# A change to a kernel

A Trainium2 kernel in raw Bass. Each change is traced through the code before it is run; then its result is given, and at the end why.

## The inputs

From the reference program:

~~~python
kernel_name = 'mk_perceiver_d1_seqx_r4_1b18ce'
~~~

The reference program's inputs, by name, type and shape:

~~~text
x: float32 [16, 64, 256]
ctx_1024: float32 [16, 1601, 256]
L0_xattn_Wq: float32 [256, 256]
L0_xattn_bq: float32 [256]
L0_xattn_Wk: float32 [256, 256]
L0_xattn_bk: float32 [256]
L0_xattn_Wv: float32 [256, 256]
L0_xattn_bv: float32 [256]
L0_xattn_Wo: float32 [256, 256]
L0_xattn_bo: float32 [256]
L0_attn_W_in: float32 [1160, 256]
L0_attn_W_conv: float32 [512, 1, 4]
L0_attn_b_conv: float32 [512]
L0_attn_A_log: float32 [8, 64, 64]
L0_attn_D: float32 [8, 64]
L0_attn_dt_bias: float32 [8]
L0_attn_norm_w: float32 [512]
L0_attn_W_out: float32 [256, 512]
L0_ffn_Ws1: float32 [256, 1024]
L0_ffn_bs1: float32 [1024]
L0_ffn_Ws2: float32 [512, 256]
L0_ffn_bs2: float32 [256]
L0_ffn_We1: float32 [12, 256, 1536]
L0_ffn_be1: float32 [12, 1536]
L0_ffn_We2: float32 [12, 768, 256]
L0_ffn_be2: float32 [12, 256]
L0_ffn_Wr: float32 [256, 12]
L0_ffn_br: float32 [12]
~~~

## The kernel

This version passes the check below. Parts that the changes do not touch are left out, as marked.

~~~python
from contextlib import ExitStack
import numpy as np
import concourse.bass as bass
from concourse import mybir
F32 = mybir.dt.float32
F32R = mybir.dt.float32r
BF16 = mybir.dt.bfloat16
U32 = mybir.dt.uint32
ALU = mybir.AluOpType
ACT = mybir.ActivationFunctionType
AX_X = mybir.AxisListType.X
P = 128
NB, L, D = 16, 64, 256
TOK = NB * L
TT = TOK // P
KD = D // P
LN_EPS = 1e-5
S = 1601
# ... lines 19 to 26 left out
KCH = [(s0, min(KW, S - s0)) for s0 in range(0, S, KW)]
S_FIRST = len(KCH) // 2 * KW
NK = KD * len(KCH)
SLOTS = 5
SLOT = [k for _ in range(4) for k in range(4)] + [k for _ in range(2) for k in range(5)]
SUM_LAG = 2
# ... lines 33 to 44 left out
class Chain:
    def __init__(self, eng, sem):
        self.eng, self.sem, self.n = eng, sem, 0
    def did(self, ins):
        self.n += 1
        ins.then_inc(self.sem, 1)
        return self.n
    def wait(self):
        self.eng.wait_ge(self.sem, self.n)
    def link(self, ins):
        self.did(ins)
        self.wait()
def load_context(sp, d, a, n, par, h):
    s0, s1 = ((0, S_FIRST), (S_FIRST, S))[h]
    sp.dma_start(a["ctxT"][par][:, :, s0:s1], d["ctxT"][n].rearrange("(c p) s -> p c s", p=P)[:, :, s0:s1])\
      .then_inc(a["ctx_loaded"][par][h], 16)
def load_weights(sp, d, sb, a, m, ssm_loaded, slots_cleared):
    sp.dma_start(a["wq"][:, :, :], d["wq"].rearrange("(c p) n -> p c n", p=P)).then_inc(a["q_loaded"], 16)
    sp.dma_start(a["bq"][:, :], d["bq"]).then_inc(a["q_loaded"], 16)
    sp.dma_start(a["wk"][:, :, :], d["wk"].rearrange("(c p) n -> p c n", p=P)).then_inc(a["loaded"], 16)
    load_context(sp, d, a, 0, 0, 0)
    for name in ("wv", "wo"):
        sp.dma_start(a[name][:, :, :], d[name].rearrange("(c p) n -> p c n", p=P)).then_inc(a["loaded"], 16)
    sp.dma_start(a["bk"][:, :], d["bk"]).then_inc(a["loaded"], 16)
    sp.dma_start(a["bv"][:, :], d["bv"].partition_broadcast(P)).then_inc(a["loaded"], 16)
# ... lines 70 to 74 left out
    sp.dma_start(d["x_slots"].rearrange("(t p) d -> p t d", p=P),
                 sb["zeros"][:, :].unsqueeze(1).broadcast_to([P, RTILES, D])).then_inc(slots_cleared, 16)
def load_inputs(nc, d, sb):
    with ExitStack() as ctx:
# ... lines 79 to 83 left out
        def _(sp):
# ... lines 85 to 87 left out
        def _(pool):
            c = Chain(pool, made)
# ... lines 90 to 100 left out
        def _(dve):
            dve.wait_ge(made, 7)
            for i in range(HQ):
                for c in range(KD):
                    ins = nc.vector.tensor_reduce(sb["qmask"][:, c * HQ + i:c * HQ + i + 1], sb["hmask"][:, i::HQ],
                                                  AX_X, ALU.add)
            for i in range(HG):
                ins = nc.vector.tensor_reduce(sb["gmask"][:, i:i + 1], sb["hmask"][:, i::HG], AX_X, ALU.add)
            ins.then_inc(chain, 1)
def layer_norm(nc, sb, tag, xln=None, loads=None):
    with ExitStack() as ctx:
# ... lines 112 to 115 left out
        if xln is None:
            xln = ctx.enter_context(nc.sbuf_tensor(f"{tag}_xln", [P, TT, D], F32))
        ps = ctx.enter_context(nc.psum_tensor(f"{tag}_ps", [P, 4, 512], F32))
# ... lines 119 to 125 left out
        if loads:
            @block.sync
            def _(sp):
                loads(sp)
        @block.vector
        def _(dve):
            c = Chain(dve, chain)
# ... lines 133 to 138 left out
            nc.vector.tensor_scalar(vare[:, :], mv[:, :, 1], LN_EPS, None, ALU.add).then_inc(var_ready, 1)
            dve.wait_ge(rstd_ready, 1)
            for t in range(TT):
                nc.vector.tensor_scalar(xln[:, t, :], sb["x"][:, t, :], mv[:, t, 0:1], rstd[:, t:t + 1],
                                        ALU.subtract, ALU.mult).then_inc(xln_ready, 1)
        @block.gpsimd
        def _(pool):
# ... lines 146 to 148 left out
        def _(pe):
# ... lines 150 to 157 left out
        @block.scalar
        def _(act):
            for t in range(TT):
                act.wait_ge(turned, t + 1)
                nc.scalar.copy(sb["xlnT"][:, :, t * P:(t + 1) * P],
                               ps[:, t % 4, 0:KD * P].rearrange("p (c s) -> p c s", c=KD)).then_inc(copied, 1)
def load_ssm(sp, d, m, loaded):
    w = d["w_inT"].rearrange("(c p) n -> p c n", p=P)
    bcol, ccol = 2 * DI, 2 * DI + NS
    for dst, src in ((m["wzx"][:, :, :], w[:, :, 0:2 * DI]),
                     (m["wb"][:, :, 0:NS], w[:, :, bcol:bcol + NS]), (m["wb"][:, :, NS:P], w[:, :, bcol:bcol + NS]),
                     (m["wc"][:, :, 0:NS], w[:, :, ccol:ccol + NS]), (m["wc"][:, :, NS:P], w[:, :, ccol:ccol + NS]),
                     (m["wdt"][:, :, :], w[:, :, ccol + NS:ccol + NS + NH]),
                     (m["convw"][:, :, :], d["w_conv"]), (m["convb"][:, :], d["b_conv"]),
                     (m["dtb"][:, :], d["dt_bias"].rearrange("(h a) -> h a", a=1)), (m["A"][:, :], d["a_log"]),
                     (m["dskip"][:, :], d["dskip"]), (m["nw"][:, :], d["norm_w"]),
                     (m["w_out"][:, :, :], d["w_outT"].rearrange("(c p) n -> p c n", p=P))):
        sp.dma_start(dst, src).then_inc(loaded, 16)
SSM_LOADS = 13
A_LOADS = 6
def build_selectors(pool, m, made):
    c = Chain(pool, made)
    c.link(pool.memset(m["sel"][:, :, :, :], 0.0))
    c.link(pool.memset(m["seldt"][:, :, :], 0.0))
    c.link(pool.memset(m["fold"][:, :, :], 0.0))
    c.link(pool.memset(m["ones"][:, :], 1.0))
    for i in range(3):
        v = m["sel"][32 * i:32 * i + 32, :, :, :]
        c.link(pool.affine_select(out=v, in_=v, compare_op=ALU.not_equal, fill=1.0, base=0,
                                  pattern=[[-2, 16], [-1, 2], [0, NS]], channel_multiplier=1))
    flat = m["fold"][:, :, :].rearrange("p j k -> p (j k)")
    for e in range(2):
        c.link(pool.memset(flat[NS * e:NS * (e + 1), e::34], 1.0))
    for i in range(3):
        c.link(pool.affine_select(out=m["seldt"][:, :, :], in_=m["seldt"][:, :, :], compare_op=ALU.not_equal,
                                  fill=1.0, base=-NH * i, pattern=[[-1, NH], [0, P]], channel_multiplier=1))
def query_projection(nc, sb, a):
    with ExitStack() as ctx:
        wq, bq, loaded = a["wq"], a["bq"], a["q_loaded"]
        bqs = ctx.enter_context(nc.sbuf_tensor("bqs", [P, KD], F32))
        ps = ctx.enter_context(nc.psum_tensor("q_ps", [P, 4, 512], F32))
        scaled = ctx.enter_context(nc.semaphore("q_scaled"))
        done = ctx.enter_context(nc.semaphore("q_done"))
        block = ctx.enter_context(nc.Block())
        @block.tensor
        def _(pe):
            pe.wait_ge(loaded, 32)
            for m in range(KD):
                for n in range(2):
                    for k in range(KD):
                        ins = nc.tensor.matmul(ps[:, 2 * m + n, :], wq[:, k, m * P:(m + 1) * P],
                                               sb["xlnT"][:, k, n * 512:(n + 1) * 512],
                                               start=(k == 0), stop=(k == KD - 1))
                    ins.then_inc(done, 1)
        @block.scalar
        def _(act):
            act.wait_ge(loaded, 32)
            nc.scalar.mul(bqs[:, :], bq[:, :], DH ** -0.5).then_inc(scaled, 1)
            act.wait_ge(scaled, 1)
            for j in range(2 * KD):
                m, n = j // 2, j % 2
                act.wait_ge(done, j + 1)
                nc.scalar.activation(a["qT"][:, m, n * 512:(n + 1) * 512], ps[:, j, :], ACT.Identity,
                                     bias=bqs[:, m:m + 1], scale=DH ** -0.5)
def attention(nc, d, sb, a, m):
    with ExitStack() as ctx:
        def sbuf(name, shape, dt=F32):
            return ctx.enter_context(nc.sbuf_tensor(name, shape, dt))
        def sem(name):
            return ctx.enter_context(nc.semaphore(name))
        ctxT, ctx_loaded = a["ctxT"], a["ctx_loaded"]
        kT = [sbuf(f"kT{b}", [P, KD, S]) for b in range(2)]
        qbd = [sbuf(f"qbd{b}", [P, KD, HG, L]) for b in range(2)]
# ... lines 231 to 236 stand in the diff
        rz = sbuf("rz", [P, 2, H])
# ... lines 238 to 250 stand in the diff
        max_ready = sem("max_ready")
        sub_ready = sem("sub_ready")
        exp_ready = sem("exp_ready")
        half_ready = sem("half_ready")
        quarter_ready = sem("quarter_ready")
        z_ready = sem("z_ready")
        rz_ready = sem("rz_ready")
        vn_ready = sem("vn_ready")
        pv_done = sem("pv_done")
        o_ready = sem("o_ready")
        o_masked = sem("o_masked")
        o_read = sem("o_read")
        block = ctx.enter_context(nc.Block())
        def pairs(eng, batch, tail=None):
            for par in range(2):
                batch(par, par)
            with eng.Fori(1, NB // 2 - 1) as it:
                for par in range(2):
                    batch(it * 2 + par, par)
            for par in range(2):
                batch(NB - 2 + par, par)
            if tail:
                tail()
        def is_first(n):
            return isinstance(n, int) and n == 0
        def is_last(n):
            return isinstance(n, int) and n == NB - 1
        def before(t, par, back):
            i = (NT * par + t - back) % (2 * NT)
            return ROWS[i % NT], SLOT[i], i % 2
        def kept(q):
            c, j, pair = q // 4, q // 2 % 2, q % 2
            return HG * KD * j + HG * c + HQ * pair
        @block.sync
        def _(sp):
            def batch(n, par):
                if isinstance(n, int) and n < 2:
                    return
                for h, tiles in enumerate((-(-S_FIRST // P), NT)):
                    sp.wait_ge(v_product, (n - 2) * NT + tiles)
                    load_context(sp, d, a, n, par, h)
            pairs(sp, batch)
        @block.gpsimd
        def _(pool):
            def spread_part(n, par, j):
                pool.tensor_tensor(
                    qbd[par][:, j, :, :],
                    a["qT"][:, j, bass.ds(n * L, L)].unsqueeze(1).broadcast_to([P, HG, L]),
                    sb["gmask"][:, :].unsqueeze(2).broadcast_to([P, HG, L]), ALU.mult).then_inc(qbd_ready, 1)
            def scale_values(g, par, t):
                rows, slot, i = before(t, par, SUM_LAG)
                pool.wait_ge(rz_ready, g + 1)
                pool.wait_ge(vb_ready, g + 1)
                if not (isinstance(g, int) and g < 4):
                    pool.wait_ge(pv_done, g - 3)
                pool.tensor_tensor(vn[0:rows, slot, :].rearrange("p (h e) -> p h e", h=H),
                                   vb[0:rows, slot, :].rearrange("p (h e) -> p h e", h=H),
                                   rz[0:rows, i, :].unsqueeze(2).broadcast_to([rows, H, DH]), ALU.mult)\
# ... lines 309 to 314 stand in the diff
                for t in range(NT):
                    g = n * NT + t
                    rows, slot, i = before(t, par, 0)
                    if not (isinstance(g, int) and g < SUM_LAG):
                        scale_values(g - SUM_LAG, par, t)
                    pool.wait_ge(exp_ready, g + 1)
                    if not (isinstance(g, int) and g < 1):
                        pool.wait_ge(quarter_ready, g)
                    pool.tensor_tensor(half[0:rows, :, :], prob[0:rows, slot, :, 0:L // 2],
                                       prob[0:rows, slot, :, L // 2:L], ALU.add).then_inc(half_ready, 1)
                    pool.wait_ge(half_ready, g + 1)
                    if not (isinstance(g, int) and g < 2):
                        pool.wait_ge(z_ready, g - 1)
                    pool.tensor_tensor(quarter[0:rows, i, :, :], half[0:rows, :, 0:L // 4],
                                       half[0:rows, :, L // 4:L // 2], ALU.add).then_inc(quarter_ready, 1)
                    if t in (3, 5) and not is_last(n):
                        spread_part(n + 1, 1 - par, (t - 3) // 2)
            def tail():
                for k in range(SUM_LAG):
                    scale_values(NB * NT - SUM_LAG + k, 0, k)
            pairs(pool, batch, tail)
        @block.scalar
        def _(act):
            def keys(n, par, j):
                m, (s0, w) = j % KD, KCH[j // KD]
                act.wait_ge(k_product, n * NK + j + 1)
                nc.scalar.activation(kT[par][:, m, s0:s0 + w], ps_k[j % 2][:, 0:w], ACT.Identity,
                                     bias=a["bk"][:, m:m + 1]).then_inc(kT_ready, 1)
            def batch(n, par):
                if is_first(n):
                    for j in range(NK):
# ... lines 346 to 352 stand in the diff
                    nc.scalar.activation(prob[0:rows, slot, :, :], prob[0:rows, slot, :, :], ACT.Exp)\
                        .then_inc(exp_ready, 1)
            act.wait_ge(a["loaded"], 16 * A_LOADS)
            pairs(act, batch)
        @block.tensor
        def _(pe):
            def keys(n, par, j):
                m, (s0, w) = j % KD, KCH[j // KD]
                if j % (NK // 2) == 0:
                    pe.wait_ge(ctx_loaded[par][j // (NK // 2)], (n - par) * 8 + 16)
                if not (is_first(n) and j < 2):
                    pe.wait_ge(kT_ready, n * NK + j - 1)
                for k in range(KD):
                    ins = nc.tensor.matmul(ps_k[j % 2][:, 0:w], a["wk"][:, k, m * P:(m + 1) * P],
                                           ctxT[par][:, k, s0:s0 + w], start=(k == 0), stop=(k == KD - 1))
                ins.then_inc(k_product, 1)
            def values_product(g, n, par, t, back):
                rows, slot, i = before(t, par, back)
                tile = (NT * par + t - back) % NT
                pe.wait_ge(vn_ready, g + 1)
                if tile == 0 and not is_first(n):
                    pe.wait_ge(o_masked, n)
                for q in range(H // HQ):
                    j, c = q % (HC // HQ), q // (HC // HQ)
                    ins = nc.tensor.matmul(ps_o[HQ * DH * j:HQ * DH * (j + 1), c * HQ * L:(c + 1) * HQ * L],
                                           vn[0:rows, slot, HQ * DH * q:HQ * DH * (q + 1)],
                                           prob[0:rows, slot, kept(q):kept(q) + HQ, :].rearrange("p h l -> p (h l)"),
                                           start=(tile == 0 and c == 0), stop=(tile == NT - 1),
                                           skip_group_check=True)
                ins.then_inc(pv_done, 1)
            def batch(n, par):
                if is_first(n):
                    for j in range(NK):
                        keys(0, 0, j)
                for t in range(NT):
# ... lines 388 to 398 stand in the diff
                        pe.wait_ge(qbd_ready, (n + 1) * KD)
                    if not (isinstance(g, int) and g < 2):
                        pe.wait_ge(sub_ready, g - 1)
                    for c in range(KD):
                        for j in range(P // GR):
                            group = slice(GR * j, GR * (j + 1))
                            ins = nc.tensor.matmul(ps_s[i][0:rows, j, c * HG * L:(c + 1) * HG * L],
                                                   kT[par][group, c, s0:s0 + rows],
                                                   qbd[par][group, c, :, :].rearrange("p h l -> p (h l)"),
                                                   start=True, stop=True, skip_group_check=True)
                    ins.then_inc(scores_ready, 1)
                    if t >= NT - NK and not is_last(n):
                        keys(n + 1, 1 - par, t - NT + NK)
                    if not (isinstance(g, int) and g < LAG):
                        values_product(g - LAG, n - 1 if t < LAG else n, par, t, LAG)
            def tail():
# ... lines 415 to 420 stand in the diff
            def sum_tile(g, par, t):
                rows, slot, i = before(t, par, SUM_LAG)
                dve.wait_ge(quarter_ready, g + 1)
                if not (isinstance(g, int) and g < 2):
                    dve.wait_ge(rz_ready, g - 1)
                nc.vector.tensor_reduce(z[0:rows, i, :], quarter[0:rows, i, :, :], AX_X, ALU.add)\
                    .then_inc(z_ready, 1)
            def invert_tile(g, par, t):
                rows, slot, i = before(t, par, SUM_LAG)
                dve.wait_ge(z_ready, g + 1)
                if not (isinstance(g, int) and g < 2):
                    dve.wait_ge(vn_ready, g - 1)
                nc.vector.reciprocal(rz[0:rows, i, :].rearrange("p (c j h) -> p j c h", c=KD, h=HG),
                                     z[0:rows, i, :].rearrange("p (j c h) -> p j c h", c=KD, h=HG)).then_inc(rz_ready, 1)
            def take_output(n):
                o = ps_o[:, 0:KD * HQ * L].rearrange("p (c i l) -> p (c i) l", c=KD, i=HQ)
                dve.wait_ge(pv_done, n * NT + NT)
                if not is_first(n):
                    dve.wait_ge(o_read, n)
                nc.vector.tensor_tensor(
                    otmp[:, :, :, :].rearrange("p c i l -> p (c i) l"), o,
                    sb["qmask"][:, :].unsqueeze(2).broadcast_to([P, KD * HQ, L]), ALU.mult).then_inc(o_masked, 1)
            def fold_output(n):
                dve.wait_ge(o_masked, n + 1)
                nc.vector.tensor_reduce(a["oT"][:, :, bass.ds(n * L, L)],
                                        otmp[:, :, :, :].rearrange("p c i l -> p c l i"), AX_X, ALU.add)\
                    .then_inc(o_read, 1)
            def batch(n, par):
                for t in range(NT):
                    g = n * NT + t
                    rows, slot, i = before(t, par, 0)
                    early = isinstance(g, int) and g < 4
# ... lines 453 to 463 stand in the diff
                    dve.wait_ge(scores_ready, g + 1)
                    nc.vector.tensor_reduce(mx[0:rows, slot, :], scores, AX_X, ALU.max).then_inc(max_ready, 1)
                    dve.wait_ge(max_ready, g + 1)
                    if not early:
                        dve.wait_ge(pv_done, g - 3)
                    nc.vector.tensor_tensor(prob[0:rows, slot, :, :], scores,
                                            mx[0:rows, slot, :].unsqueeze(2).broadcast_to([rows, H, L]),
                                            ALU.subtract).then_inc(sub_ready, 1)
                    if t == LAG - 1 and not is_first(n):
                        take_output(n - 1)
                    if t == LAG and not is_first(n):
                        fold_output(n - 1)
            def tail():
                for k in range(SUM_LAG):
                    g = NB * NT - SUM_LAG + k
                    sum_tile(g, 0, k)
# ... lines 480 to 486 stand in the diff
        ps = ctx.enter_context(nc.psum_tensor("op_ps", [P, TT, 512], F32))
        biased = ctx.enter_context(nc.semaphore("op_biased"))
        done = ctx.enter_context(nc.semaphore("op_done"))
        block = ctx.enter_context(nc.Block())
        @block.tensor
        def _(pe):
            for t in range(TT):
                for c in range(KD):
                    ins = nc.tensor.matmul(ps[:, t, 0:D], a["oT"][:, c, t * P:(t + 1) * P], a["wo"][:, c, :],
                                           start=(c == 0), stop=(c == KD - 1))
                ins.then_inc(done, 1)
        @block.vector
        def _(dve):
            for t in range(TT):
                nc.vector.tensor_tensor(sb["x"][:, t, :], sb["x"][:, t, :], a["bo"][:, :], ALU.add).then_inc(biased, 1)
            for t in range(TT):
                dve.wait_ge(done, t + 1)
                dve.wait_ge(biased, t + 1)
                nc.vector.tensor_tensor(sb["x"][:, t, :], sb["x"][:, t, :], ps[:, t, 0:D], ALU.add)
def move_parts(sp, m, moved, s):
    for i, part in enumerate(m["part"]):
        if s == 0:
            sp.dma_start(m["dt3"][NH * i:NH * (i + 1), :], part[0:NH, 0, :]).then_inc(moved[0], 16)
            continue
        for q in range(4):
            sp.dma_start(m["xs3"][32 * i:32 * i + 32, 4 * (s - 1) + q, :],
                         part[32 * q:32 * q + 32, s % PARTS, :]).then_inc(moved[s % PARTS], 16)
def moves(s):
    return 3 if s == 0 else 12
def ssm_projections(nc, d, sb, m, f, loaded, moved):
    with ExitStack() as ctx:
        def sbuf(name, shape, dt=F32):
            return ctx.enter_context(nc.sbuf_tensor(name, shape, dt))
        def sem(name):
            return ctx.enter_context(nc.semaphore(name))
        conv = sbuf("conv", [P, 2, NB, L])
        dt_v = sbuf("dt_v", [NH, NB, L])
        dt_a = sbuf("dt_a", [NH, NB, L])
        part = m["part"]
        left = sbuf("left", [P, 2, TOK])
        ps = [ctx.enter_context(nc.psum_tensor(f"sp_ps{i}", [P, 2, 512], F32)) for i in range(4)]
        product = sem("sp_product")
        bc_ready = sem("sp_bc_ready")
        z_ready = sem("sp_z_ready")
        a_exp = sem("sp_a_exp")
        conv_bias = sem("sp_conv_bias")
        conv_chain = sem("sp_conv_chain")
        conv_done = sem("sp_conv_done")
        x_ready = sem("sp_x_ready")
        dt_act = sem("sp_dt_act")
        dt_ready = sem("sp_dt_ready")
        hi_ready = sem("sp_hi_ready")
        left_ready = sem("sp_left_ready")
        mid_ready = sem("sp_mid_ready")
        lo_ready = sem("sp_lo_ready")
        cleared, made, left_bias = sem("sp_cleared"), sem("sp_made"), sem("sp_left_bias")
        f["bias"] = sbuf("bias", [96, 2 * HR + D])
        f["rounded"] = sbuf("rounded", [96, 2 * HR + D], BF16)
        block = ctx.enter_context(nc.Block())
        jobs = [("dt", 0)] + [("x", c) for c in range(XC)] + [("b", 0), ("c", 0)] + [("z", c) for c in range(XC)]
        def out_of(eng, j):
            kind, c = jobs[j]
            if kind == "dt":
                eng.wait_ge(dt_act, 2)
            elif kind == "x":
                eng.wait_ge(conv_done, c + 1)
            elif kind in "bc":
                eng.wait_ge(bc_ready, 1 + (kind == "c"))
            else:
                eng.wait_ge(z_ready, c + 1)
        def banks(j, rows=P):
            return ps[j % 4][0:rows, :, :].rearrange("p a s -> p (a s)")
        def source(s):
            return dt_a[:, :, :].rearrange("p b l -> p (b l)") if s == 0 else m["xs"][:, s - 1, :]
# ... lines 561 to 563 left out
        def _(pool):
# ... lines 565 to 568 left out
        def _(sp):
# ... lines 570 to 574 left out
        def _(pe):
# ... lines 576 to 589 left out
        def _(act):
            def conv_first(c):
# ... lines 592 to 594 left out
                nc.scalar.activation(conv[:, c % 2, :, :].rearrange("p b l -> p (b l)"), banks(c + 1), ACT.Identity,
# ... lines 596 to 600 left out
            def high(s):
# ... lines 602 to 607 left out
                nc.scalar.copy(part[0][0:rows_of(s), s % PARTS, :], source(s)).then_inc(hi_ready, 1)
            def middle(s):
                act.wait_ge(left_ready, s + 1)
                nc.scalar.copy(part[1][0:rows_of(s), s % PARTS, :], left[0:rows_of(s), s % 2, :]).then_inc(mid_ready, 1)
# ... lines 612 to 616 left out
            dc = Chain(act, dt_act)
            dc.did(nc.scalar.activation(v, banks(0, NH), ACT.Identity, bias=m["dtb"][:, 0:1]))
# ... lines 619 to 641 left out
        def _(dve):
            cc = Chain(dve, conv_chain)
            def convolve(c):
                dve.wait_ge(conv_bias, c + 1)
                x4 = banks(c + 1).rearrange("p (b l) -> p b l", b=NB)
                for k in range(1, 4):
                    out = conv[:, c % 2, :, k:L]
                    ins = nc.vector.scalar_tensor_tensor(out=out, in0=x4[:, :, 0:L - k],
                                                         scalar=m["convw"][:, c, 3 - k:4 - k], in1=out,
                                                         op0=ALU.mult, op1=ALU.add)
# ... lines 652 to 654 left out
            def leave(s):
# ... lines 656 to 658 left out
                nc.vector.tensor_tensor(left[0:rows_of(s), s % 2, :], source(s), part[0][0:rows_of(s), s % PARTS, :],
                                        ALU.subtract).then_inc(left_ready, 1)
            def low(s):
                dve.wait_ge(mid_ready, s + 1)
                nc.vector.tensor_tensor(part[2][0:rows_of(s), s % PARTS, :], left[0:rows_of(s), s % 2, :],
                                        part[1][0:rows_of(s), s % PARTS, :], ALU.subtract).then_inc(lo_ready, 1)
# ... lines 665 to 670 left out
            nc.vector.scalar_tensor_tensor(out=dt_a[:, :, :], in0=dt_v[:, :, :], scalar=0.0, in1=dt_a[:, :, :],
                                           op0=ALU.max, op1=ALU.add).then_inc(dt_ready, 1)
# ... lines 673 to 690 left out
def state_space(nc, sb, m, moved):
    with ExitStack() as ctx:
        def sbuf(name, shape, dt=F32):
            return ctx.enter_context(nc.sbuf_tensor(name, shape, dt))
        def sem(name):
            return ctx.enter_context(nc.semaphore(name))
# ... lines 697 to 700 left out
        ps_dt = ctx.enter_context(nc.psum_tensor("ps_dt", [P, 2, 512], F32))
        ps_x = [ctx.enter_context(nc.psum_tensor(f"ps_x{i}", [P, 2, 512], F32)) for i in range(XBS)]
        ps_y = ctx.enter_context(nc.psum_tensor("ps_y", [P, 2, 512], F32))
# ... lines 704 to 723 left out
        def has(c, k, back):
            return k >= back or not isinstance(c, int)
        @block.sync
        def _(sp):
# ... lines 728 to 730 left out
        def _(pe):
            def fold(c, k, g):
                q, j = order[k]
                pe.wait_ge(seen_ready, g + 1)
                if k == 0 and not isinstance(c, int):
# ... lines 736 to 741 left out
            def chunk(c):
                splits = (0, 1) if isinstance(c, int) else range(XC + 1)
# ... lines 744 to 770 left out
        def _(act):
# ... lines 772 to 783 left out
        def _(dve):
            def scan(c, k, g):
                dve.wait_ge(inp_ready, g + 1)
                dve.wait_ge(decay_ready, g + 1)
                if k >= STATES or not isinstance(c, int):
                    dve.wait_ge(seen_ready, g - STATES + 1)
                nc.vector.tensor_tensor_scan(state[:, k % STATES, :], decay[:, k % DECAYS, :], flat(ps_x[k % XBS]),
                                             0.0, ALU.mult, ALU.add).then_inc(state_ready, 1)
            def take_output(c):
                dve.wait_ge(folded, c * UNITS + UNITS)
                x = m["xs"][:, bass.ds(c, 1), :].rearrange("p a s -> p (a s)")
                nc.vector.scalar_tensor_tensor(out=x, in0=x, scalar=m["dskip"][:, bass.ds(c, 1)], in1=flat(ps_y),
                                               op0=ALU.mult, op1=ALU.add).then_inc(y_skip, 1)
# ... lines 797 to 801 left out
            def chunk(c):
                for k in range(UNITS):
# ... lines 804 to 808 left out
                    if not isinstance(c, int):
# ... lines 810 to 818 left out
        def _(pool):
# ... lines 820 to 828 left out
def ssm_output(nc, sb, m):
    with ExitStack() as ctx:
        ms = ctx.enter_context(nc.sbuf_tensor("so_ms", [P, TT], F32))
        rr = ctx.enter_context(nc.sbuf_tensor("so_rr", [P, TT], F32))
        ps_m = ctx.enter_context(nc.psum_tensor("so_ps_m", [P, 512], F32))
        ps = ctx.enter_context(nc.psum_tensor("so_ps", [P, TT, D], F32))
# ... lines 835 to 843 left out
        def _(act):
# ... lines 845 to 847 left out
        def _(pe):
# ... lines 849 to 861 left out
        def _(dve):
# ... lines 863 to 865 left out
            for c in range(1, XC):
# ... lines 867 to 869 left out
                nc.vector.tensor_tensor(m["xs"][:, 0, :], m["xs"][:, 0, :], m["xs"][:, c, :], ALU.add)\
                    .then_inc(folded, 1)
            dve.wait_ge(summed, 1)
            nc.vector.tensor_scalar(ms[:, :], ps_m[:, 0:TT], 1.0 / DI, RMS_EPS, ALU.mult, ALU.add)\
                .then_inc(mean_ready, 1)
            dve.wait_ge(rr_ready, 1)
            for t in range(TT):
                dve.wait_ge(product, t // 2 * 2 + 2)
                nc.vector.scalar_tensor_tensor(out=sb["x"][:, t, :], in0=ps[:, t, :], scalar=rr[:, t:t + 1],
                                               in1=sb["x"][:, t, :], op0=ALU.mult, op1=ALU.add)
        @block.gpsimd
        def _(pool):
            pool.wait_ge(mean_ready, 1)
            pool.tensor_tensor(rr[:, :], ms[:, :], sb["minus_half"][:, :], ALU.pow).then_inc(rr_ready, 1)
def load_experts(sp, d, f, cleared):
# ... lines 885 to 887 left out
    for i in range(3):
        r = 32 * i
        sp.dma_start(f["bias"][r:r + E, 0:2 * HR], d["be1"]).then_inc(f["bias_loaded"], 16)
        sp.dma_start(f["bias"][r:r + E, 2 * HR:2 * HR + D], d["be2"]).then_inc(f["bias_loaded"], 16)
        sp.dma_start(f["bias"][r + E:r + E + 1, 0:2 * HS], d["bs1"]).then_inc(f["bias_loaded"], 16)
        sp.dma_start(f["bias"][r + E:r + E + 1, 2 * HR:2 * HR + D], d["bs2"]).then_inc(f["bias_loaded"], 16)
# ... lines 894 to 897 left out
def build_routing(pool, f, made):
    def iota(out, pattern, mult=0):
        return pool.iota(out, pattern=pattern, base=0, channel_multiplier=mult, allow_small_or_imprecise_dtypes=True)
    c = Chain(pool, made)
# ... lines 902 to 905 left out
    c.link(pool.memset(f["before"][:, :], 1.0))
    c.link(pool.affine_select(out=f["before"][:, :], in_=f["before"][:, :], compare_op=ALU.is_ge, fill=0.0,
# ... lines 908 to 912 left out
    for i in range(3):
        rows = slice(32 * i, 32 * i + 32)
        c.link(iota(f["part_row"][rows, :], [[0, 1]], 1))
        c.link(pool.affine_select(out=f["sel_shared"][rows, :], in_=f["sel_shared"][rows, :], compare_op=ALU.not_equal,
                                  fill=1.0, base=-E, pattern=[[0, P]], channel_multiplier=1))
def bias_parts(pool, sb, f, chain):
    c = Chain(pool, chain)
    def zero(rows):
        return sb["zeros"][rows, 0:1].broadcast_to([32, 2 * HR + D])
    pool.wait_ge(f["bias_loaded"], 16 * 12)
    for i in range(3):
        rows = [slice(r, r + 32) for r in range(32 * i, 96, 32)]
        c.link(pool.tensor_tensor(f["biases"][rows[0], :], f["bias"][rows[0], :], zero(rows[0]), ALU.add))
        for r in rows[1:]:
            c.link(pool.tensor_tensor(f["rounded"][r, :], f["bias"][r, :], zero(r), ALU.add))
            c.link(pool.tensor_tensor(f["bias"][r, :], f["bias"][r, :], f["rounded"][r, :], ALU.subtract))
def experts(nc, d, sb, f):
    with ExitStack() as ctx:
        def sbuf(name, shape, dt=F32):
            return ctx.enter_context(nc.sbuf_tensor(name, shape, dt))
        def sem(name):
            return ctx.enter_context(nc.semaphore(name))
# ... lines 935 to 951 left out
        slot = sbuf("slot", [P, TT * 2], U32)
# ... lines 953 to 959 left out
        w2 = [sbuf(f"w2_{b}", [P, HR // P * D]) for b in range(BUFS)]
        xg = [sbuf(f"xg_{b}", [P, D]) for b in range(BUFS)]
# ... lines 962 to 965 left out
        y = [sbuf(f"y_{b}", [P, D]) for b in range(BUFS)]
# ... lines 967 to 969 left out
        back = sbuf("back", [P, TT, 2, D])
        ps_a = [ctx.enter_context(nc.psum_tensor(f"e_ps_a{i}", [P, 512], F32)) for i in range(2)]
        ps_g = [ctx.enter_context(nc.psum_tensor(f"e_ps_g{i}", [P, 512], F32)) for i in range(2)]
        ps_h = [ctx.enter_context(nc.psum_tensor(f"e_ps_h{i}", [P, 512], F32)) for i in range(2)]
        ps_y = ctx.enter_context(nc.psum_tensor("e_ps_y", [P, 512], F32))
        ps_x = ctx.enter_context(nc.psum_tensor("e_ps_x", [P, 512], F32))
        ps_l, ps_r = ps_x[:, D:D + TT * E], ps_x[:, D + TT * E:D + TT * E + (TT + 1) * E]
# ... lines 977 to 1006 left out
        def known(v, below):
            return isinstance(v, int) and v < below
# ... lines 1009 to 1016 left out
        def next_tile(kind, T, turn, b):
            if kind == "shared":
                return (TT, 0, 0) if T == TT - 1 else None
            if isinstance(T, int) and T == TT + RTILES - 1:
# ... lines 1021 to 1025 left out
        def _(sp):
# ... lines 1027 to 1030 left out
            def one(kind, T, turn, b):
                if not (isinstance(turn, int) and turn == RTILES // BUFS - 1):
# ... lines 1033 to 1044 left out
        def _(pool):
            pool.wait_ge(f["slots_cleared"], 16)
            pool.wait_ge(slot_ready, 1)
            for t in range(TT):
                for i in range(2):
                    j = 2 * t + i
                    pool.indirect_dma_start(d["x_slots"][:, :],
                                            bass.IndirectOffsetOnAxis(ap=slot[:, j:j + 1], axis=0),
# ... lines 1053 to 1063 left out
            for t in range(TT):
                for i in range(2):
                    j = 2 * t + i
                    pool.indirect_dma_start(back[:, t, i, :], None, d["y_slots"][:, :],
                                            bass.IndirectOffsetOnAxis(ap=slot[:, j:j + 1], axis=0))\
                        .then_inc(y_back[t], 16)
        @block.tensor
        def _(pe):
# ... lines 1072 to 1103 left out
            def down(kind, T, turn, b, half):
# ... lines 1105 to 1110 left out
                if half == 0:
# ... lines 1112 to 1115 left out
                    nc.tensor.matmul(ps_y[:, 0:D], biases, f["biases"][:, 2 * HR:2 * HR + D], start=True, stop=False)
                pe.wait_ge(hidT_ready, q + 1)
                for c in range(chunks):
                    ins = nc.tensor.matmul(ps_y[:, 0:D], hidT[:, half, c * P:(c + 1) * P],
# ... lines 1120 to 1142 left out
            def count():
                pe.wait_ge(taken_ready, 1)
                nc.tensor.matmul(ps_r, f["before"][:, :], f["taken"][:, :, :].rearrange("p t e -> p (t e)"),
# ... lines 1146 to 1167 left out
        def _(act):
# ... lines 1169 to 1174 left out
            def take_turned(kind, T, turn, b, half):
# ... lines 1176 to 1179 left out
                nc.scalar.copy(hidT[:, half, 0:w], ps_h[half][:, 0:w]).then_inc(hidT_ready, 1)
            def split_high(T, turn, b, half):
# ... lines 1182 to 1184 left out
                nc.scalar.copy(w1h[half][:, :, :], columns(w1[b], half)).then_inc(high_done, 1)
            def take_x_high(T, turn, b):
                act.wait_ge(x_turned, T - TT + 1)
                nc.scalar.copy(xTh[b][:, :, :].rearrange("p c s -> p (c s)"), ps_x[:, 0:D]).then_inc(xTh_ready, 1)
            def one(kind, T, turn, b):
                after = next_tile(kind, T, turn, b)
                for half in range(2):
                    if kind == "routed" and half == 0:
                        split_high(T, turn, b, 1)
                    elif after and half == 1:
# ... lines 1195 to 1200 left out
                if kind == "shared" and T == 1:
                    act.wait_ge(mine_ready, 1)
                    nc.scalar.copy(sel[:, :, :], mine[:, :].unsqueeze(2).broadcast_to([96, RTILES, P]))\
# ... lines 1204 to 1210 left out
        def _(dve):
            c = Chain(dve, chain)
            def choose():
                dve.wait_ge(logits_ready, 1)
                c.link(nc.vector.tensor_tensor(logit[:, :, :], ps_l.rearrange("p (t e) -> p t e", t=TT),
                                               f["br"][:, :].unsqueeze(1).broadcast_to([P, TT, E]), ALU.add))
# ... lines 1217 to 1220 left out
                nc.vector.tensor_tensor(diff[:, :], top[:, :, 1], top[:, :, 0], ALU.subtract).then_inc(diff_ready, 1)
# ... lines 1222 to 1229 left out
                nc.vector.tensor_tensor(f["taken"][:, 0:TT, :], pick[:, :, 0, :], pick[:, :, 1, :], ALU.add)\
                    .then_inc(taken_ready, 1)
            def weigh():
                dve.wait_ge(ex_ready, 1)
                c.link(nc.vector.tensor_scalar(den[:, :], ex[:, :], 1.0, None, ALU.add))
                c.link(nc.vector.reciprocal(share[:, :, 0], den[:, :]))
                c.link(nc.vector.tensor_tensor(share[:, :, 1], ex[:, :], share[:, :, 0], ALU.mult))
            def assign_tiles():
# ... lines 1238 to 1241 left out
                c.link(nc.vector.tensor_reduce(tiles[:, :], above[:, :, :], AX_X, ALU.add))
                c.link(nc.vector.tensor_tensor_scan(upto[:, :], f["one"][:, :], tiles[:, :], 0.0, ALU.mult, ALU.add))
            def assign_owners():
# ... lines 1245 to 1247 left out
                c.link(nc.vector.tensor_reduce(owner[:, :], passed[:, :, :], AX_X, ALU.add))
                c.link(nc.vector.tensor_scalar(owner[:, :], owner[:, :], float(E - 1), None, ALU.min))
                c.link(nc.vector.tensor_scalar(weight_row_f[:, :], owner[:, :], float(P), f["row"][:, 0:1],
                                               ALU.mult, ALU.add))
# ... lines 1252 to 1254 left out
            def assign_rows():
                c.link(nc.vector.tensor_tensor(first[:, :], upto[:, :], tiles[:, :], ALU.subtract))
                c.link(nc.vector.scalar_tensor_tensor(out=place[:, :, :],
                                                      in0=first[:, :].unsqueeze(1).broadcast_to([P, TT, E]),
                                                      scalar=float(P), in1=rank[:, 0:TT, :], op0=ALU.mult, op1=ALU.add))
# ... lines 1260 to 1262 left out
                c.link(nc.vector.tensor_reduce(slot_f[:, :, :].rearrange("p t i -> p (t i)"),
                                               placed[:, :, :, :].rearrange("p t i e -> p (t i) e"), AX_X, ALU.add))
                nc.vector.tensor_copy(slot[:, :], slot_f[:, :, :].rearrange("p t i -> p (t i)")).then_inc(slot_ready, 1)
# ... lines 1266 to 1273 left out
            def take_x_low(T, turn, b):
                dve.wait_ge(xTh_ready, T - TT + 1)
                nc.vector.tensor_tensor(xTl[b][:, :, :].rearrange("p c s -> p (c s)"), ps_x[:, 0:D],
                                        xTh[b][:, :, :].rearrange("p c s -> p (c s)").bitcast(F32), ALU.subtract)\
                    .then_inc(xT_ready, 1)
            def split_low(T, turn, b, half):
                dve.wait_ge(high_done, (T - TT) * 2 + half + 1)
                nc.vector.tensor_tensor(w1l[half][:, :, :], columns(w1[b], half), w1h[half][:, :, :].bitcast(F32),
                                        ALU.subtract).then_inc(split_done, 1)
            def take_y(kind, T, turn, b):
                dve.wait_ge(down_done, T * 2 + 2)
                if kind == "shared":
                    nc.vector.tensor_tensor(sb["x"][:, T, :], sb["x"][:, T, :], ps_y[:, 0:D], ALU.add)\
                        .then_inc(y_taken, 1)
                else:
                    if not known(turn, 1):
                        dve.wait_ge(y_stored[b], turn * 16)
                    nc.vector.tensor_copy(y[b][:, :], ps_y[:, 0:D]).then_inc(y_taken, 1)
# ... lines 1292 to 1307 left out
            def tail():
                take_y("routed", TT + RTILES - 1, RTILES // BUFS - 1, BUFS - 1)
                for t in range(TT):
                    dve.wait_ge(y_back[t], 32)
                    for i in range(2):
                        if i == 1:
                            c.wait()
                        ins = nc.vector.scalar_tensor_tensor(out=sb["x"][:, t, :], in0=back[:, t, i, :],
                                                             scalar=share[:, t, i:i + 1], in1=sb["x"][:, t, :],
                                                             op0=ALU.mult, op1=ALU.add)
# ... lines 1318 to 1322 left out
def perceiver_layer(nc, d):
    with ExitStack() as ctx:
        def sbuf(name, shape, dt=F32, to=ctx):
            return to.enter_context(nc.sbuf_tensor(name, shape, dt))
        sb = {"x": sbuf("x_sb", [P, TT, D]), "xlnT": sbuf("xlnT", [P, KD, TOK]), "ident": sbuf("ident", [P, P]),
              "hmask": sbuf("hmask", [P, HC]), "qmask": sbuf("qmask", [P, KD * HQ]),
              "gmask": sbuf("gmask", [P, HG]),
              "minus_half": sbuf("minus_half", [P, TT]), "zeros": sbuf("zeros", [P, D])}
# ... lines 1331 to 1333 left out
        f.update({n: sbuf(n, s, dt) for n, s, dt in (
            ("wr", [P, KD, E], F32), ("br", [P, E], F32), ("experts", [P, E], F32), ("row", [P, 1], F32),
            ("part_row", [96, 1], F32), ("tile_no", [P, RTILES], F32), ("full", [P, TT], F32), ("one", [P, E], F32),
            ("before", [P, P], BF16), ("all", [P, P], BF16), ("taken", [P, TT + 1, E], BF16),
            ("sel_shared", [96, P], BF16), ("biases", [96, 2 * HR + D], BF16))})
        with ExitStack() as ssm:
            ssm_loaded = ssm.enter_context(nc.semaphore("ssm_loaded"))
            m = {n: sbuf(n, s, dt, to=ssm) for n, s, dt in (
# ... lines 1342 to 1345 left out
                ("w_out", [P, XC, D], F32))}
            with ExitStack() as part:
                a = {n: part.enter_context(nc.semaphore(f"a_{n}")) for n in ("q_loaded", "loaded")}
                a["ctx_loaded"] = [[part.enter_context(nc.semaphore(f"ctx_loaded{b}_{h}")) for h in range(2)]
                                   for b in range(2)]
                a["ctxT"] = [sbuf(f"ctxT{b}", [P, KD, S], to=part) for b in range(2)]
                a.update({n: sbuf(n, s, to=part) for n, s in (
                    ("qT", [P, KD, TOK]), ("oT", [P, KD, TOK]), ("wk", [P, KD, D]),
                    ("wv", [P, KD, D]), ("wo", [P, KD, D]), ("bk", [P, KD]), ("bv", [P, D]), ("bo", [P, D]))})
                with ExitStack() as early:
                    a.update({"wq": sbuf("wq", [P, KD, D], to=early), "bq": sbuf("bq", [P, KD], to=early)})
# ... lines 1357 to 1362 left out
            f.update({n: sbuf(n, s, dt, to=ssm) for n, s, dt in (
                ("ws1", [P, KD, 2 * HS], F32), ("ws2", [P, HS // P, D], F32))})
# ... lines 1365 to 1376 left out
def kernel(**inputs):
# ... lines 1378 to 1384 left out
    lay = {
        "x": g["x"].reshape(TOK, D),
        "ctxT": g["ctx_1024"].transpose(0, 2, 1),
        "wq": g["L0_xattn_Wq"], "bq": by_feature(g["L0_xattn_bq"]), "wk": g["L0_xattn_Wk"], "bk": by_feature(g["L0_xattn_bk"]),
        "wv": g["L0_xattn_Wv"], "bv": g["L0_xattn_bv"], "wo": g["L0_xattn_Wo"], "bo": g["L0_xattn_bo"],
# ... lines 1390 to 1399 left out
        "we2": g["L0_ffn_We2"].reshape(E, HR // P, P, D).transpose(0, 2, 1, 3).reshape(E * P, HR // P * D),
# ... lines 1401 to 1408 left out
    d["out"] = nc.dram_tensor("out_0_dram", (TOK, D), _mybir.dt.float32, kind="ExternalOutput").ap()
    for name in ("x_slots", "y_slots"):
        d[name] = nc.dram_tensor(name, (RTILES * P, D), _mybir.dt.float32, kind="Internal").ap()
    perceiver_layer(nc, d)
    r = _run(nc, [arrays], core_ids=[0])
    return r.results[0]["out_0_dram"].reshape(NB, L, D)
~~~

## The check

Each version is built for the chip and then run in the instruction-level simulator with its race detector on. The run must end, and the outputs must be finite and agree with the reference within bounds. A version can fail by a data race, a semaphore race, a deadlock, NaN or inf, wrong values, a read of memory that it has not written, or a refusal by the build. The simulator fills memory that was never written with NaN and refuses most reads of bytes that still belong to an earlier tile. The race detector takes semaphore waits and drains, with what follows from them, as order. Queue order serves between TensorE's matmuls and transposes, except in the row-tile case below; on another engine it does not order a compute instruction's write after an earlier compute instruction's read, whatever the distance. It also counts as data races, when nothing orders them, two engines on one PSUM bank and 32-partition quadrant, reads included; two matmuls from different row tiles of one tiling mode into one bank and quadrant; and two Pool instructions in which different Q7 cores both read or both write the same 16 partitions, the cores being counted from each operand's start partition. A wait on an engine's compute instruction covers its earlier compute instructions. Most reads of SBUF or PSUM bytes last written under another tensor's name are refused, padding included.

## Change 1, to the kernel above

~~~diff
--- before.py
+++ after.py
@@ -231,6 +231,9 @@
         prob = sbuf("prob", [P, SLOTS, H, L])
         mx = sbuf("mx", [P, SLOTS, H])
         vb = sbuf("vb", [P, SLOTS, D])
+        bvp = sbuf("bvp", [96, D], BF16)
+        bv_left = sbuf("bv_left", [96, D])
+        ones_row = sbuf("ones_row", [96, P], BF16)
         half = sbuf("half", [P, H, L // 2])
         quarter = sbuf("quarter", [P, 2, H, L // 4])
         z = sbuf("z", [P, 2, H])
@@ -238,13 +241,15 @@
         vn = sbuf("vn", [P, SLOTS, D])
         otmp = sbuf("otmp", [P, KD, HQ, L])
         ps_s = [ctx.enter_context(nc.psum_tensor(f"ps_s{i}", [P, 2, 512], F32)) for i in range(2)]
-        ps_v = ctx.enter_context(nc.psum_tensor("ps_v", [P, 512], F32))
+        ps_v = ctx.enter_context(nc.psum_tensor("ps_v", [P, 2, D], F32))
         ps_k = [ctx.enter_context(nc.psum_tensor(f"ps_k{i}", [P, 512], F32)) for i in range(2)]
         ps_o = ctx.enter_context(nc.psum_tensor("ps_o", [P, 512], F32))
         qbd_ready = sem("qbd_ready")
         selectors = sem("selectors")
         k_product = sem("k_product")
         kT_ready = sem("kT_ready")
+        ones_ready = sem("ones_ready")
+        bv_chain = sem("bv_chain")
         v_product = sem("v_product")
         vb_ready = sem("vb_ready")
         scores_ready = sem("scores_ready")
@@ -309,6 +314,10 @@
                     .then_inc(vn_ready, 1)
             def batch(n, par):
                 if is_first(n):
+                    c = Chain(pool, ones_ready)
+                    c.link(pool.memset(ones_row[:, :], 0.0))
+                    for r in range(0, 96, 32):
+                        c.link(pool.memset(ones_row[r:r + 1, :], 1.0))
                     for j in range(KD):
                         spread_part(0, 0, j)
                     build_selectors(pool, m, selectors)
@@ -346,7 +355,11 @@
                         keys(0, 0, j)
                 for t in range(NT):
                     g = n * NT + t
-                    rows, slot, _ = before(t, par, 0)
+                    rows, slot, i = before(t, par, 0)
+                    act.wait_ge(v_product, g + 1)
+                    if not (isinstance(g, int) and g < 4):
+                        act.wait_ge(vn_ready, g - 3)
+                    nc.scalar.copy(vb[0:rows, slot, :], ps_v[0:rows, i, 0:D]).then_inc(vb_ready, 1)
                     if t >= NT - NK and not is_last(n):
                         keys(n + 1, 1 - par, t - NT + NK)
                     act.wait_ge(sub_ready, g + 1)
@@ -388,11 +401,12 @@
                     g = n * NT + t
                     rows, slot, i = before(t, par, 0)
                     s0 = t * P
-                    if not (isinstance(g, int) and g < 1):
-                        pe.wait_ge(vb_ready, g)
+                    if not (isinstance(g, int) and g < 2):
+                        pe.wait_ge(vb_ready, g - 1)
+                    nc.tensor.matmul(ps_v[0:rows, i, :], ones_row[:, 0:rows], bvp[:, :], start=True, stop=False)
                     for k in range(KD):
-                        ins = nc.tensor.matmul(ps_v[0:rows, 0:D], ctxT[par][:, k, s0:s0 + rows],
-                                               a["wv"][:, k, :], start=(k == 0), stop=(k == KD - 1))
+                        ins = nc.tensor.matmul(ps_v[0:rows, i, :], ctxT[par][:, k, s0:s0 + rows],
+                                               a["wv"][:, k, :], start=False, stop=(k == KD - 1))
                     ins.then_inc(v_product, 1)
                     if t == 0:
                         pe.wait_ge(kT_ready, n * NK + NK)
@@ -415,6 +429,8 @@
                 for k in range(LAG):
                     values_product(NB * NT - LAG + k, NB - 1, 0, k, LAG)
             pe.wait_ge(a["loaded"], 16 * A_LOADS)
+            pe.wait_ge(ones_ready, 4)
+            pe.wait_ge(bv_chain, 9)
             pairs(pe, batch, tail)
         @block.vector
         def _(dve):
@@ -453,11 +469,6 @@
                     summed = not (isinstance(g, int) and g < SUM_LAG)
                     if summed:
                         sum_tile(g - SUM_LAG, par, t)
-                    dve.wait_ge(v_product, g + 1)
-                    if not early:
-                        dve.wait_ge(vn_ready, g - 3)
-                    nc.vector.tensor_tensor(vb[0:rows, slot, :], ps_v[0:rows, 0:D], a["bv"][0:rows, :], ALU.add)\
-                        .then_inc(vb_ready, 1)
                     if summed:
                         invert_tile(g - SUM_LAG, par, t)
                     scores = ps_s[i][0:rows, :, :].rearrange("p c (h l) -> p (c h) l", h=HC)
@@ -480,7 +491,17 @@
                     invert_tile(g, 0, k)
                 take_output(NB - 1)
                 fold_output(NB - 1)
+            def value_bias_parts():
+                c = Chain(dve, bv_chain)
+                for i in range(3):
+                    r = slice(32 * i, 32 * i + 32)
+                    c.link(nc.vector.tensor_copy(bvp[r, :], a["bv"][r, :]))
+                    for k in range(i):
+                        src = bv_left if k else a["bv"]
+                        c.link(nc.vector.tensor_tensor(bv_left[r, :], src[r, :], bvp[r, :], ALU.subtract))
+                        c.link(nc.vector.tensor_copy(bvp[r, :], bv_left[r, :]))
             dve.wait_ge(a["loaded"], 16 * A_LOADS)
+            value_bias_parts()
             pairs(dve, batch, tail)
 def output_projection(nc, sb, a):
     with ExitStack() as ctx:
~~~

### Trace

1. The diff, hunk by hunk.
- Hunk 1 adds SBUF `bvp` [96,256] BF16, `bv_left` [96,256] F32 and `ones_row` [96,128] BF16.
- Hunk 2 turns `ps_v` from [P,512] F32 into [P,2,D] F32, and adds semaphores `ones_ready` and `bv_chain`.
- Hunk 3 has Pool memset `ones_row` through a Chain on `ones_ready`.
- Hunk 4 has ACT wait on `v_product` and `vn_ready`, copy `ps_v[0:rows, i, 0:D]` into `vb`, and increment `vb_ready`.
- Hunk 5 has PE wait `vb_ready >= g-1` instead of `g`, adds a bias matmul with `start=True`, and writes half `i`.
- Hunk 6 has PE wait on `ones_ready` 4 and `bv_chain` 9.
- Hunk 7 removes the DVE bias add with its two waits.
- Hunk 8 has DVE build the three bias parts.

2. New SBUF names: growth per partition is 512 + 1024 + 256 = 1792 bytes. The total cannot be formed because many allocations are left out. PSUM: `ps_s` takes 2 × 4096 bytes, or 4 banks. `ps_k` takes 2 banks and `ps_o` takes 1. `ps_v` takes 2 × 256 × 4 = 2048 bytes, exactly 1 bank. The sum is 8 banks, so it fits.

3. `ones_ready` count: one memset of all rows, then r = 0, 32, 64, gives 1 + 3 = 4. PE waits for 4. Each link waits, so the overlapping Pool writes to `ones_row` are ordered. Closed by `pe.wait_ge(ones_ready, 4)`.

4. `bv_chain` count: i=0 gives 1, i=1 gives 1+2 = 3, i=2 gives 1+4 = 5, and the sum is 9. PE waits for 9. Every link waits before the next instruction, so the same-engine reads after writes have a semaphore, which the Trainium skill's Vector engine page calls for.

5. Values of the parts. Rows 0..31 hold bf16(bv). In rows 32..63, `bv_left = bv - bvp`, then its rounding. Rows 64..95 go through k=0 (bv minus high, rounded to middle) and k=1 (left minus middle, rounded to low). `a["bv"]` is partition-broadcast, so each row holds the whole bias. `ones_row` is 1 only at partitions 0, 32 and 64, and the other rows of `bvp` are finite and multiplied by 0. The product is high + middle + low. `bvp[32i:32i+32]` is fully written for all 96 rows, so nothing unwritten enters the K=96 contraction. The two SBUF inputs of each subtract start on the same partition.

6. Accumulation: the bias matmul has `start=True, stop=False` over 256 columns, then k=0 and k=1 have `start=False`. For rows = 128 the group is bias + two products. For the last tile, 1601 - 12·128 = 65 rows, all operands use 0:65. `start=True` on half 1 clears the bits of the whole bank, half 0 included. Does that break half 0's group? Group g-1 is finished on PE before group g begins, and the clear leaves data alone. No value is lost there.

7. ACT writing `vb`: slot reuse distance is at least 4 (tile 4 reuses slot 0; tile 16 reuses tile 12's slot; tile 21 reuses tile 16's; tile 26 reuses tile 21's). `act.wait_ge(vn_ready, g - 3)` means scale of g-4 is complete, the last reader of that slot. Pool still waits `vb_ready >= g+1` before reading.

8. Progress: the removed DVE waits were `v_product g+1` and `vn_ready g-3`, and both moved to ACT. Tile 0: PE does keys, products, waits `kT_ready` NK, which ACT supplies before its t loop. At tile g, ACT needs scale of g-4. Pool issues that at its tile g-2, after exp of g-3, with rz and vb of g-4. All of those come earlier in ACT's and DVE's order. No cycle appears. DVE's scores read waits on `scores_ready` and does not depend on the removed waits.

9. The bank of `ps_v`: does anything keep PE's write of tile g away from ACT's read of tile g-1? Run tile 0: PE writes half 0 (i=0) and increments `v_product` to 1. ACT's `act.wait_ge(v_product, 1)` passes and `nc.scalar.copy(vb[...], ps_v[0:rows, 0, 0:D])` may run. PE meanwhile waits `kT_ready` at NK (ACT keys, issued before the copy), waits `qbd_ready`, and issues scores 0. The `sub_ready` wait is skipped for g<2. At g=1 the guard `if not (isinstance(g, int) and g < 2)` skips the `vb_ready` wait altogether. PE then issues the bias matmul into `ps_v[0:128, 1, :]`. Nothing PE has waited on comes from ACT's copy 0.

10. Do lines 388 to 398, or other waits between, help? The first `vb_ready` wait is at g=2, with value 1, after product 1 has been issued. The diff shows the part of the loop up to `kT_ready`. The `kT_ready` NK wait follows ACT's key activations, which precede copy 0 in ACT's order, so it covers nothing of the copy.

11. A middle trip, g=20: PE waits `vb_ready >= 19`, so copies up to tile 18 are done, but copy 19 is not. Between product 19 and product 20, PE waits `sub_ready >= 18` (sub up to tile 17) and `vn_ready` for tile 19-LAG, which covers vb of that tile at most. The value of LAG is left out, but tile 19-LAG is earlier than 19 for any positive lag. A key wait in the late tiles names a `kT_ready` value whose ACT instruction may cover copies only up to that point, and does not exist in most tiles. So copy 19 reads half 1 while product 20 writes half 0.

12. Are these the same bank and quadrant? Half 0 is bytes 0..1023 and half 1 is bytes 1024..2047 of one 2 KiB bank, on partitions 0..127. The Trainium skill's PSUM page says two engines on one bank × quadrant collide even with disjoint columns. The check counts that as a data race. The old `pe.wait_ge(vb_ready, g)` ordered every copy before the next product. The relaxed `g - 1` would need two banks.

13. Weighing: the counts, values, slot reuse and progress hold. The unordered pair is ACT's copy of tile 0 against PE's bias matmul of tile 1, sharing `ps_v`'s single bank, with no semaphore path on any schedule. It is met at the second tile, before any output exists. The forecast is a data race in the form of a PSUM bank conflict.

Verdict before the run: it fails with a data race (chance of passing: 4 in 100).

### Result

The version failed with a data race.

~~~text
PsumBankConflict: PSUM bank conflict (core 0): Activation READ(ps_v) and the earlier PE WRITE(ps_v) both use PSUM bank 4, partitions 0-31, and nothing orders them: the earlier instruction is PE instruction #58 and engine Activation is only synchronized with PE instructions through #51.
Prior Instruction I-1986 :  PE Matmult out=[dt.float32@ps_v_set+256:[[512, 128], [1, 256]]] in=[dt.float32@wv_set+256:[[512, 128], [1, 256]], dt.float32@ctxT0_set+1729:[[3202, 128], [1, 128]]] start_tensor_calc=False stop_tensor_calc=True tile_size=(128, 128) tile_position=(0, 0)  update:S[v_product]++1
Current Instruction I-1296 : ACT TensorCopy wait:S[v_product]>=1 out=[dt.float32@vb_set:[[1280, 128], [1, 256]]] in=[dt.float32@ps_v_set:[[512, 128], [1, 256]]]  update:S[vb_ready]++1
~~~

## Trying a fix

Steps 9 and 12 found this fault: Activation's copy of tile 0 from `ps_v` and PE's write at offset 256, half 1, share PSUM bank 4. All eight banks are taken, so `pe.wait_ge(vb_ready, g - 1)` must again wait for `g`, starting at tile 1.

~~~diff
--- before.py
+++ after.py
@@ -402,6 +402,6 @@
                     rows, slot, i = before(t, par, 0)
                     s0 = t * P
-                    if not (isinstance(g, int) and g < 2):
-                        pe.wait_ge(vb_ready, g - 1)
+                    if not (isinstance(g, int) and g < 1):
+                        pe.wait_ge(vb_ready, g)
                     nc.tensor.matmul(ps_v[0:rows, i, :], ones_row[:, 0:rows], bvp[:, :], start=True, stop=False)
                     for k in range(KD):
~~~

Every copy up to tile g-1 now finishes before PE's bias matmul of tile g, while `v_product` orders the copy after the products. The new wait closes no cycle: copy g-1 needs product g-1, exponentials through g-2 and the scaling of g-5, all from earlier tiles. Bias by matmul and evacuation on Activation stay, and no space is added. The left-out LAG and an order once supplied by the removed DVE waits are the remaining risks, both small. Chance of passing: 91 in 100.

The patched version passed the check.

The pass confirms that waiting for `vb_ready` at `g` closes the conflict in the simulator; the patched version was not run on a chip. It cures the fault but gives up the overlap of product g with copy g-1, so the two halves buy nothing here. "must again wait" is too strong: one of the two `ps_k` banks could go to `ps_v`, with stricter key waits.

## Why change 1 failed

The deciding rule is bank by quadrant, not address; it stands in the check and on the Trainium skill's PSUM page. Before the change, `pe.wait_ge(vb_ready, g)` kept DVE's read of tile g-1 from `ps_v` ahead of PE's write of tile g. A chip would be exposed too: that page measures a TensorE write against a ScalarE read on one bank and quadrant at the same time as an error with mostly wrong read data. This kernel on a chip: not run.

The trace in hindsight. Steps 9 and 12 decided it. The message names product 1's k=1 matmul where steps 9 and 13 named its bias matmul.

Step 11 is false in "does not exist in most tiles". A key chunk must fit 512 columns, so 1601 needs at least 4 chunks and NK is at least 8; key steps then stand in at least 8 of 13 tiles. The finding survives, since key j waits for `n * NK + j - 1`, which covers key j-2 and so copies only through two tiles back.

Step 11 is also false in "covers vb of that tile at most": Pool scales tile h only after its wait on exp of h+1, which stands after copy h+1 in ACT's order, so `vn_ready` for tile 19-LAG covers copies through 20-LAG. For g=20 the finding therefore needs LAG of at least 2, not any positive lag; the pair of tiles 0 and 1 does not depend on it.

Step 7 is false in "scale of g-4 is complete, the last reader of that slot" where the reuse distance is 5, as for tile 21: the last reader is g-5, which the wait also covers.

Step 6 is false in "all operands use 0:65": the output and the stationary operands are cut to 65, while `bvp[:, :]` and `a["wv"][:, k, :]` are used whole. Its finding does not depend on this.

The pass of the patched version settles the doubts on space, counts and progress. LAG and KW are left out.

To carry over. When a wait is relaxed so that two engines may access two parts of a PSUM buffer at the same time, compute the parts' byte offsets and partitions and check that they fall in different 2 KiB banks or in different 32-partition quadrants.
